# Embedding lookup, pairwise dot products and a three-layer MLP per batch

A Trainium2 kernel in raw Bass, and a series of changes to it. Each change is traced through the code, then its result is given.

The kernel processes a batch of 512 in four tiles of 128 rows, each engine running its own instruction stream and meeting the others only through semaphores. Six fields are looked up by one-hot matmuls over tables split into three BF16 parts, and the other twenty by indirect DMA; the tensor engine transposes the gathered rows and the dense row into `tr_ps`, and the scalar and vector engines copy them into `xt`. Per tile, four sets of gram matmuls alternate between two `gram_ps` buffers, the scalar and vector engines copy their quadrants into `gram_sb`, and `dve.transpose` turns that into `pairs` and increments `pairs_ready`. Both engines then copy rectangles of `pairs` into `packed`, whose last eight columns were zeroed at the start, and the tensor engine transposes `packed` back and runs the three layers. `act_ps` and `dve_ps` keep the two engines' PSUM reads in separate banks during that last part.

## The inputs

The reference program's inputs, by name, type and shape:

~~~text
r_dense_x: float32 [512, 128]
ids: int32 [512, 26]
tbl_0: float32 [1000, 128]
tbl_1: float32 [1250, 128]
tbl_2: float32 [1250, 128]
tbl_3: float32 [12500, 128]
tbl_4: float32 [1000, 128]
tbl_5: float32 [1250, 128]
tbl_6: float32 [12500, 128]
tbl_7: float32 [1000, 128]
tbl_8: float32 [125000, 128]
tbl_9: float32 [1250, 128]
tbl_10: float32 [1250, 128]
tbl_11: float32 [1000, 128]
tbl_12: float32 [1000, 128]
tbl_13: float32 [1000, 128]
tbl_14: float32 [1250, 128]
tbl_15: float32 [1000, 128]
tbl_16: float32 [12500, 128]
tbl_17: float32 [1000, 128]
tbl_18: float32 [12500, 128]
tbl_19: float32 [12500, 128]
tbl_20: float32 [1250, 128]
tbl_21: float32 [1250, 128]
tbl_22: float32 [12500, 128]
tbl_23: float32 [1000, 128]
tbl_24: float32 [1250, 128]
tbl_25: float32 [12500, 128]
W_top1: float32 [479, 512]
b_top1: float32 [512]
W_top2: float32 [512, 256]
b_top2: float32 [256]
W_top3: float32 [256, 1]
~~~

## The kernel

This version passes the check below.

~~~python
from contextlib import ExitStack
import numpy as np
import concourse.bass as bass
from concourse import mybir
P = 128
B = 512
D = 128
N_FIELDS = 26
N_SLOTS = 27
N1, N2 = 512, 256
TILES = B // P
Q = 4
G = P // Q
PAD = 32
ONEHOT = [0, 4, 7, 11, 12, 13]
OH_CHUNKS = 8
OH_K = 1000 // OH_CHUNKS
GATHERED = [f for f in range(N_FIELDS) if f not in ONEHOT]
NG = len(GATHERED)
NO = len(ONEHOT)
SLOT_FIELD = [N_FIELDS] + GATHERED + ONEHOT
NT = -(-(NG + 1) // 4)
NJ = N_SLOTS - 1
SETS = 4
SET_G = G // SETS
RECTS = [(1, 2)] + [(j, 3) for j in range(3, N_SLOTS, 3)]
NC = 3
def rect_at(r):
    return sum(nj * (j0 + nj - 1) for j0, nj in RECTS[:r])
N_PACKED = rect_at(len(RECTS))
assert N_PACKED <= NC * P
ACT_RECTS = [8, 7]
ALU = mybir.AluOpType
ACT = mybir.ActivationFunctionType
F32 = mybir.dt.float32
F16 = mybir.dt.float16
BF16 = mybir.dt.bfloat16
I32 = mybir.dt.int32
def tower(nc, dense, ids, ids_by_field, tables, w1_pairs, w1_dense, b1, w2, b2, w3, out):
    with ExitStack() as ctx:
        def sb(name, shape, dt=F32):
            return ctx.enter_context(nc.sbuf_tensor(name, shape, dt))
        def psum(name, shape):
            return ctx.enter_context(nc.psum_tensor(name, shape, F32))
        def sem(name):
            return ctx.enter_context(nc.semaphore(name))
        ids_sb = sb("ids_sb", [P, TILES, N_FIELDS], I32)
        dense_sb = sb("dense_sb", [P, TILES, D])
        rows = sb("rows", [P, TILES, NG, D])
        xt = sb("xt", [P, TILES, P, PAD])
        dense_t = sb("dense_t", [P, TILES, P])
        gram_sb = sb("gram_sb", [P, NJ, G])
        pairs = sb("pairs", [P, NJ, PAD])
        packed = sb("packed", [P, NC * P])
        pairs_t = sb("pairs_t", [P, NC, P])
        h1 = sb("h1", [P, N1 // P, P])
        h2 = sb("h2", [P, N2 // P, P])
        y_sb = sb("y_sb", [P, TILES])
        w1p_sb = sb("w1p_sb", [P, NC, N1])
        w1d_sb = sb("w1d_sb", [P, N1])
        w2_sb = sb("w2_sb", [P, N1 // P, N2])
        w3_sb = sb("w3_sb", [P, N2 // P])
        b1_sb = sb("b1_sb", [P, N1 // P])
        b2_sb = sb("b2_sb", [P, N2 // P])
        ident = sb("ident", [P, P])
        row_of = sb("row_of", [P, OH_CHUNKS], I32)
        row_f = sb("row_f", [P, OH_CHUNKS])
        id_rows = sb("id_rows", [P, NO, B], I32)
        id16 = sb("id16", [P, 2, B], F16)
        onehot = sb("onehot", [P, 2, OH_CHUNKS, B], BF16)
        table = sb("table", [P, 3, OH_CHUNKS, D])
        rest = sb("rest", [P, 2, OH_CHUNKS, D])
        low = sb("low", [P, 2, OH_CHUNKS, D], BF16)
        tr_ps = [psum(f"tr_ps{i}", [P, 4, P]) for i in range(2)]
        gram_ps = [psum(f"gram_ps{i}", [P, 2, 512]) for i in range(2)]
        act_ps = psum("act_ps", [P, 512])
        dve_ps = psum("dve_ps", [P, 512])
        pick_ps = [act_ps, dve_ps]
        ids_in = sem("ids_in")
        dense_in = sem("dense_in")
        weights_in = sem("weights_in")
        id_rows_in = sem("id_rows_in")
        table_in = [sem(f"table_in{i}") for i in range(3)]
        gathered = [[sem(f"gathered{t}_{n}") for n in range(NT)] for t in range(TILES)]
        ident_zero = sem("ident_zero")
        consts = sem("consts")
        row_ready = sem("row_ready")
        pad_zero = sem("pad_zero")
        id16_ready = sem("id16_ready")
        rest_ready = sem("rest_ready")
        picks_ready = sem("picks_ready")
        pick_done = sem("pick_done")
        pick_out = sem("pick_out")
        tr_ready = sem("tr_ready")
        tr_out_dve = sem("tr_out_dve")
        tr_out_act = sem("tr_out_act")
        gram_ready = sem("gram_ready")
        gram_out_dve = sem("gram_out_dve")
        gram_out_act = sem("gram_out_act")
        pairs_ready = sem("pairs_ready")
        packed_dve = sem("packed_dve")
        packed_act = sem("packed_act")
        back_ready = sem("back_ready")
        back_out_dve = sem("back_out_dve")
        back_out_act = sem("back_out_act")
        h1_ready = sem("h1_ready")
        h1_out_dve = sem("h1_out_dve")
        h1_out_act = sem("h1_out_act")
        h2_ready = sem("h2_ready")
        h2_out_dve = sem("h2_out_dve")
        h2_out_act = sem("h2_out_act")
        y_ready = sem("y_ready")
        y_out = sem("y_out")
        stored = sem("stored")
        block = ctx.enter_context(nc.Block())
        def bank_slots(n):
            return range(4 * n, min(4 * n + 4, NG + 1))
        def gram_block(s, q):
            return gram_sb[PAD * q:PAD * (q + 1), :, s * SET_G:(s + 1) * SET_G].rearrange("i j (b g) -> i j b g", b=2)
        def gram_block_ps(s, q):
            v = gram_ps[s % 2][PAD * q:PAD * (q + 1), :, 0:4 * Q * NJ].rearrange("i b (g n) -> i b g n", g=4)
            return v[:, :, :, q * NJ:(q + 1) * NJ].rearrange("i b g j -> i j b g")
        def high_half(ap):
            v = ap.bitcast(BF16)
            return v.rearrange("p c (d h) -> p c d h", h=2)[:, :, :, 1]
        def group_order(bank, w):
            return bank[:, 0:w, :].rearrange("d s (q g) -> d g q s", q=Q)
        def tile_slots(t, n):
            w = len(bank_slots(n))
            return xt[:, t, :, 4 * n:4 * n + w].rearrange("d (g q) s -> d g q s", q=Q)
        def rect(r):
            j0, nj = RECTS[r]
            ni = j0 + nj - 1
            to = packed[:, rect_at(r):rect_at(r) + nj * ni].rearrange("p (j i) -> p j i", j=nj)
            return to, pairs[:, j0 - 1:j0 - 1 + nj, 0:ni]
        @block.sync
        def _(sp):
            sp.dma_start(ids_sb[:], ids.rearrange("(p t) f -> p t f", t=TILES)).then_inc(ids_in, 16)
            for o in range(NO):
                if o == 0:
                    sp.dma_start(id_rows[0:OH_K], ids_by_field.rearrange("(a o) b -> a o b", a=1)
                                 .to_broadcast([OH_K, NO, B])).then_inc(id_rows_in, 16)
                if o >= 3:
                    sp.wait_ge(pick_done, o - 2)
                sp.dma_start(table[0:OH_K, o % 3], tables[ONEHOT[o]].rearrange("(p c) d -> p c d", c=OH_CHUNKS)
                             ).then_inc(table_in[o % 3], 16)
                if o == 0:
                    sp.dma_start(dense_sb[:], dense.rearrange("(p t) d -> p t d", t=TILES)).then_inc(dense_in, 16)
            sp.wait_ge(y_out, TILES)
            sp.dma_start(out.rearrange("(p t) o -> p (t o)", t=TILES), y_sb[:]).then_inc(stored, 16)
            sp.wait_ge(stored, 16)
        @block.gpsimd
        def _(pool):
            pool.memset(ident[:], 0.0).then_inc(ident_zero, 1)
            pool.iota(row_of[:], pattern=[[1, OH_CHUNKS]], base=0, channel_multiplier=OH_CHUNKS).then_inc(row_ready, 1)
            pool.wait_ge(ident_zero, 1)
            pool.affine_select(out=ident[:], in_=ident[:], compare_op=ALU.not_equal, fill=1.0, base=0,
                               pattern=[[-1, P]], channel_multiplier=1).then_inc(consts, 1)
            pool.wait_ge(ids_in, 16)
            for t in range(TILES):
                for s in range(1, NG + 1):
                    f = SLOT_FIELD[s]
                    pool.indirect_dma_start(rows[:, t, s - 1, :], None, tables[f],
                                            bass.IndirectOffsetOnAxis(ids_sb[:, t, f:f + 1], 0)
                                            ).then_inc(gathered[t][s // 4], 16)
        @block.scalar
        def _(act):
            act.dma_start(w1p_sb[:], w1_pairs).then_inc(weights_in, 16)
            act.dma_start(w1d_sb[:], w1_dense).then_inc(weights_in, 16)
            act.dma_start(w2_sb[:], w2.rearrange("(c k) n -> k c n", k=P)).then_inc(weights_in, 16)
            act.dma_start(w3_sb[:], w3).then_inc(weights_in, 16)
            act.dma_start(b1_sb[:], b1).then_inc(weights_in, 16)
            act.dma_start(b2_sb[:], b2).then_inc(weights_in, 16)
            for o in range(NO):
                act.wait_ge(pick_done, o + 1)
                act.activation(xt[:, :, :, NG + 1 + o], pick_ps[o % 2][:].rearrange("d (t p) -> d t p", t=TILES),
                               ACT.Copy).then_inc(pick_out, 1)
            act.wait_ge(weights_in, 96)
            with act.Fori(0, TILES) as t:
                for n in range(1, NT, 2):
                    w = len(bank_slots(n))
                    act.wait_ge(tr_ready, t * NT + (n + 1))
                    act.activation(tile_slots(t, n), group_order(tr_ps[1], w), ACT.Copy).then_inc(tr_out_act, 1)
                act.wait_ge(pairs_ready, t)
                for s in range(SETS):
                    act.wait_ge(gram_ready, t * SETS + (s + 1))
                    for q in (0, 1):
                        last = act.activation(gram_block(s, q), gram_block_ps(s, q), ACT.Copy)
                    last.then_inc(gram_out_act, 1)
                act.wait_ge(pairs_ready, t + 1)
                for r in ACT_RECTS:
                    last = act.activation(*rect(r), ACT.Copy)
                last.then_inc(packed_act, 1)
                act.wait_ge(back_ready, t + 1)
                act.activation(pairs_t[:, 0, :], act_ps[:, 0:P], ACT.Copy).then_inc(back_out_act, 1)
                act.wait_ge(h1_ready, t + 1)
                for m in (0, 1):
                    last = act.activation(h1[:, m, :], act_ps[:, m * P:(m + 1) * P], ACT.Relu, bias=b1_sb[:, m:m + 1])
                last.then_inc(h1_out_act, 1)
                act.wait_ge(h2_ready, t + 1)
                act.activation(h2[:, 0, :], act_ps[:, 0:P], ACT.Relu, bias=b2_sb[:, 0:1]).then_inc(h2_out_act, 1)
        @block.vector
        def _(dve):
            dve.memset(xt[:, :, :, N_SLOTS:PAD].rearrange("d t p s -> d (t p) s"), 0.0)
            dve.memset(packed[:, N_PACKED:], 0.0).then_inc(pad_zero, 1)
            dve.wait_ge(row_ready, 1)
            dve.tensor_copy(row_f[:], row_of[:]).then_inc(row_ready, 1)
            dve.wait_ge(row_ready, 2)
            dve.wait_ge(id_rows_in, 16)
            for o in range(NO):
                b = o % 2
                if o >= 2:
                    dve.wait_ge(pick_done, o - 1)
                dve.tensor_copy(id16[0:OH_K, b], id_rows[0:OH_K, o]).then_inc(id16_ready, 1)
                dve.wait_ge(table_in[o % 3], 16 * (o // 3 + 1))
                dve.tensor_tensor(rest[0:OH_K, b], table[0:OH_K, o % 3], high_half(table[0:OH_K, o % 3]),
                                  ALU.subtract).then_inc(rest_ready, 1)
                dve.wait_ge(id16_ready, o + 1)
                for c in range(OH_CHUNKS):
                    dve.tensor_scalar(onehot[0:OH_K, b, c], id16[0:OH_K, b], row_f[0:OH_K, c:c + 1], None,
                                      ALU.is_equal)
                dve.wait_ge(rest_ready, o + 1)
                dve.tensor_tensor(low[0:OH_K, b], rest[0:OH_K, b], high_half(rest[0:OH_K, b]),
                                  ALU.subtract).then_inc(picks_ready, 1)
            dve.wait_ge(weights_in, 96)
            with dve.Fori(0, TILES) as t:
                for n in range(0, NT, 2):
                    w = len(bank_slots(n))
                    dve.wait_ge(tr_ready, t * NT + (n + 1))
                    if n == 0:
                        dve.tensor_copy(dense_t[:, t, :], tr_ps[0][:, 0, :])
                    dve.tensor_copy(tile_slots(t, n), group_order(tr_ps[0], w)).then_inc(tr_out_dve, 1)
                for s in range(SETS):
                    dve.wait_ge(gram_ready, t * SETS + (s + 1))
                    for q in (2, 3):
                        last = dve.tensor_copy(gram_block(s, q), gram_block_ps(s, q))
                    last.then_inc(gram_out_dve, 1)
                dve.wait_ge(gram_out_act, t * SETS + SETS)
                dve.wait_ge(gram_out_dve, t * SETS + SETS)
                dve.transpose(pairs[:].rearrange("p j i -> p (j i)"), gram_sb[:].rearrange("p j g -> p (j g)")
                              ).then_inc(pairs_ready, 1)
                dve.wait_ge(pairs_ready, t + 1)
                for r in range(len(RECTS)):
                    if r not in ACT_RECTS:
                        last = dve.tensor_copy(*rect(r))
                last.then_inc(packed_dve, 1)
                dve.wait_ge(back_ready, t + 1)
                dve.tensor_copy(pairs_t[:, 1:NC, :], dve_ps[:, 0:(NC - 1) * P]).then_inc(back_out_dve, 1)
                dve.wait_ge(h1_ready, t + 1)
                for m in (2, 3):
                    last = dve.tensor_scalar(h1[:, m, :], dve_ps[:, (m - 2) * P:(m - 1) * P], b1_sb[:, m:m + 1], 0.0,
                                             ALU.add, ALU.max)
                last.then_inc(h1_out_dve, 1)
                dve.wait_ge(h2_ready, t + 1)
                dve.tensor_scalar(h2[:, 1, :], dve_ps[:, 0:P], b2_sb[:, 1:2], 0.0,
                                  ALU.add, ALU.max).then_inc(h2_out_dve, 1)
                dve.wait_ge(y_ready, t + 1)
                dve.tensor_copy(y_sb[:, bass.ds(t, 1)], dve_ps[:, 0:1]).then_inc(y_out, 1)
        @block.tensor
        def _(pe):
            for o in range(NO):
                b = o % 2
                pe.wait_ge(picks_ready, o + 1)
                if o >= 2:
                    pe.wait_ge(pick_out, o - 1)
                for c in range(OH_CHUNKS):
                    parts = (high_half(table[0:OH_K, o % 3]), high_half(rest[0:OH_K, b]), low[0:OH_K, b])
                    for k, part in enumerate(parts):
                        last = pe.matmul(pick_ps[b][:], part[:, c, :], onehot[0:OH_K, b, c, :],
                                         start=(c == 0 and k == 0), stop=(c == OH_CHUNKS - 1 and k == 2))
                last.then_inc(pick_done, 1)
            pe.wait_ge(consts, 1)
            pe.wait_ge(dense_in, 16)
            for t in range(TILES):
                for n in range(NT):
                    pe.wait_ge(gathered[t][n], 16 * len([s for s in bank_slots(n) if s]))
                    before = t * ((NT + 1) // 2) + n // 2 if n % 2 == 0 else t * (NT // 2) + n // 2
                    if before:
                        pe.wait_ge(tr_out_dve if n % 2 == 0 else tr_out_act, before)
                    for s in bank_slots(n):
                        src = rows[:, t, s - 1, :] if s else dense_sb[:, t, :]
                        last = pe.transpose(tr_ps[n % 2][:, s % 4, :], src, ident[:])
                    last.then_inc(tr_ready, 1)
                pe.wait_ge(tr_out_dve, (t + 1) * ((NT + 1) // 2))
                pe.wait_ge(tr_out_act, (t + 1) * (NT // 2))
                if t == 0:
                    pe.wait_ge(pad_zero, 1)
                    pe.wait_ge(pick_out, NO)
                for s in range(SETS):
                    n = t * SETS + s
                    if n >= 2:
                        pe.wait_ge(gram_out_act, n - 1)
                        pe.wait_ge(gram_out_dve, n - 1)
                    for k in range(SET_G):
                        g = s * SET_G + k
                        group = xt[:, t, Q * g:Q * (g + 1), :]
                        last = pe.matmul(gram_ps[s % 2][:, k // 4, (k % 4) * Q * NJ:(k % 4 + 1) * Q * NJ],
                                         group, group[:, :, 1:N_SLOTS], start=True, stop=True)
                    last.then_inc(gram_ready, 1)
                pe.wait_ge(packed_act, t + 1)
                pe.wait_ge(packed_dve, t + 1)
                for c in range(NC):
                    last = pe.transpose(dve_ps[:, (c - 1) * P:c * P] if c else act_ps[:, 0:P], packed[:, c * P:(c + 1) * P], ident[:])
                last.then_inc(back_ready, 1)
                pe.wait_ge(back_out_act, t + 1)
                pe.wait_ge(back_out_dve, t + 1)
                if t == 0:
                    pe.wait_ge(weights_in, 96)
                for m in range(N1 // P):
                    dst = (act_ps if m < 2 else dve_ps)[:, m % 2 * P:(m % 2 + 1) * P]
                    pe.matmul(dst, w1d_sb[:, m * P:(m + 1) * P], dense_t[:, t, :], start=True, stop=False)
                    for c in range(NC):
                        last = pe.matmul(dst, w1p_sb[:, c, m * P:(m + 1) * P], pairs_t[:, c, :],
                                         start=False, stop=(c == NC - 1))
                last.then_inc(h1_ready, 1)
                pe.wait_ge(h1_out_act, t + 1)
                pe.wait_ge(h1_out_dve, t + 1)
                for m in range(N2 // P):
                    for c in range(N1 // P):
                        last = pe.matmul((act_ps, dve_ps)[m][:, 0:P], w2_sb[:, c, m * P:(m + 1) * P], h1[:, c, :],
                                         start=(c == 0), stop=(c == N1 // P - 1))
                last.then_inc(h2_ready, 1)
                pe.wait_ge(h2_out_act, t + 1)
                pe.wait_ge(h2_out_dve, t + 1)
                for c in range(N2 // P):
                    last = pe.matmul(dve_ps[:, 0:1], h2[:, c, :], w3_sb[:, c:c + 1], start=(c == 0),
                                     stop=(c == N2 // P - 1))
                last.then_inc(y_ready, 1)
def pair_row(i, j):
    a, b = sorted((SLOT_FIELD[i], SLOT_FIELD[j]))
    return a * (2 * N_SLOTS - a - 1) // 2 + (b - a - 1)
def kernel(**inputs):
    import concourse.bacc as bacc
    from concourse.bass_utils import run_bass_kernel_spmd as run
    a = {k: np.ascontiguousarray(v) for k, v in inputs.items()}
    w1 = a["W_top1"]
    n_pairs = N_SLOTS * (N_SLOTS - 1) // 2
    w1_pairs = np.zeros((P, NC, N1), w1.dtype)
    for r, (j0, nj) in enumerate(RECTS):
        for j in range(j0, j0 + nj):
            for i in range(j):
                c, k = divmod(rect_at(r) + (j - j0) * (j0 + nj - 1) + i, P)
                w1_pairs[k, c] = w1[pair_row(i, j)]
    laid = {
        "dense": a["r_dense_x"],
        "ids": a["ids"],
        "ids_by_field": np.ascontiguousarray(
            a["ids"].reshape(Q, G, TILES, N_FIELDS).transpose(3, 2, 1, 0).reshape(N_FIELDS, B)[ONEHOT]),
        "w1_pairs": w1_pairs,
        "w1_dense": np.ascontiguousarray(w1[n_pairs:]),
        "b1": np.ascontiguousarray(a["b_top1"].reshape(N1 // P, P).T),
        "w2": a["W_top2"],
        "b2": np.ascontiguousarray(a["b_top2"].reshape(N2 // P, P).T),
        "w3": np.ascontiguousarray(a["W_top3"].reshape(N2 // P, P).T),
    }
    for f in range(N_FIELDS):
        laid[f"table{f}"] = a[f"tbl_{f}"]
    nc = bacc.Bacc("TRN2", target_bir_lowering=False, num_devices=1)
    ap = {k: nc.dram_tensor(k, v.shape, mybir.dt.from_np(v.dtype), kind="ExternalInput").ap() for k, v in laid.items()}
    out = nc.dram_tensor("y", (B, 1), F32, kind="ExternalOutput").ap()
    tower(nc, ap["dense"], ap["ids"], ap["ids_by_field"], [ap[f"table{f}"] for f in range(N_FIELDS)],
          ap["w1_pairs"], ap["w1_dense"], ap["b1"], ap["w2"], ap["b2"], ap["w3"], out)
    return run(nc, [laid], core_ids=[0]).results[0]["y"]
~~~

## The check

Each version is built for the chip and then run in the instruction-level simulator with its race detector on. The run must end, and the outputs must be finite and agree with the reference within bounds. A version can fail by a data race (a PSUM bank conflict among them), a semaphore race, a deadlock, NaN or inf, wrong values, a read of memory that it has not written, or a refusal by the build. The simulator fills memory that was never written with NaN and refuses most reads of bytes that still belong to an earlier tile.

## Change 1, to the kernel above

~~~diff
--- before.py
+++ after.py
@@ -181,13 +181,13 @@
                     w = len(bank_slots(n))
                     act.wait_ge(tr_ready, t * NT + (n + 1))
                     act.activation(tile_slots(t, n), group_order(tr_ps[1], w), ACT.Copy).then_inc(tr_out_act, 1)
-                act.wait_ge(pairs_ready, t)
+                act.wait_ge(pairs_ready, t + 1)
                 for s in range(SETS):
                     act.wait_ge(gram_ready, t * SETS + (s + 1))
                     for q in (0, 1):
                         last = act.activation(gram_block(s, q), gram_block_ps(s, q), ACT.Copy)
                     last.then_inc(gram_out_act, 1)
-                act.wait_ge(pairs_ready, t + 1)
+                act.wait_ge(pairs_ready, t + 2)
                 for r in ACT_RECTS:
                     last = act.activation(*rect(r), ACT.Copy)
                 last.then_inc(packed_act, 1)
@@ -201,8 +201,8 @@
                 act.activation(h2[:, 0, :], act_ps[:, 0:P], ACT.Relu, bias=b2_sb[:, 0:1]).then_inc(h2_out_act, 1)
         @block.vector
         def _(dve):
-            dve.memset(xt[:, :, :, N_SLOTS:PAD].rearrange("d t p s -> d (t p) s"), 0.0)
-            dve.memset(packed[:, N_PACKED:], 0.0).then_inc(pad_zero, 1)
+            dve.memset(xt[:, :, :, N_SLOTS:PAD].rearrange("d t p s -> d (t p) s"), 0.0).then_inc(pad_zero, 1)
+            dve.memset(packed[:, N_PACKED:], 0.0).then_inc(pairs_ready, 1)
             dve.wait_ge(row_ready, 1)
             dve.tensor_copy(row_f[:], row_of[:]).then_inc(row_ready, 1)
             dve.wait_ge(row_ready, 2)
@@ -239,7 +239,7 @@
                 dve.wait_ge(gram_out_dve, t * SETS + SETS)
                 dve.transpose(pairs[:].rearrange("p j i -> p (j i)"), gram_sb[:].rearrange("p j g -> p (j g)")
                               ).then_inc(pairs_ready, 1)
-                dve.wait_ge(pairs_ready, t + 1)
+                dve.wait_ge(pairs_ready, t + 2)
                 for r in range(len(RECTS)):
                     if r not in ACT_RECTS:
                         last = dve.tensor_copy(*rect(r))
~~~

The change moves the `pad_zero` increment from the `packed` memset to the `xt` memset, makes the `packed` memset increment `pairs_ready`, and raises every wait on `pairs_ready` by one. Two things are to be checked: whether the zeroed tail of `packed` is complete before the tensor engine transposes it, and whether each raised wait on `pairs_ready` is reached exactly when the `dve.transpose` it stands for has finished.

The memset over `packed[:, N_PACKED:]` zeroes columns 376 to 383 and now increments `pairs_ready`. The tensor engine transposes `packed` after `pe.wait_ge(packed_act, t + 1)` and `pe.wait_ge(packed_dve, t + 1)`. Each of those counts is raised only beyond a wait for `pairs_ready` at `t + 2`. In tile 0 that is 2, the memset plus one `dve.transpose`, so the tail is zero before it is read. The `xt` padding that the gram matmuls read is covered by `pad_zero`, now on its own memset.

The memset and the transposes of tiles 0 to t make exactly t + 2 increments. The next transpose cannot supply one early, because it waits for `gram_out_act` increments that the scalar engine issues after its own `t + 2` wait. The earlier scalar wait, `t + 1`, stands for the memset and t transposes: in tile 0 the memset alone meets it, and later the previous transpose has read `gram_sb`. Every wait can be met, and none is met early.

Verdict: it passes the check.

Result: the version passed the check.

## Change 2, on top of change 1

~~~diff
--- before.py
+++ after.py
@@ -239,7 +239,7 @@
                 dve.wait_ge(gram_out_dve, t * SETS + SETS)
                 dve.transpose(pairs[:].rearrange("p j i -> p (j i)"), gram_sb[:].rearrange("p j g -> p (j g)")
                               ).then_inc(pairs_ready, 1)
-                dve.wait_ge(pairs_ready, t + 2)
+                dve.wait_ge(pairs_ready, t + 1)
                 for r in range(len(RECTS)):
                     if r not in ACT_RECTS:
                         last = dve.tensor_copy(*rect(r))
~~~

The change lowers the vector engine's wait on `pairs_ready` after `dve.transpose` from `t + 2` to `t + 1`, while the `packed` memset still increments that semaphore. Two things are to be checked: whether the vector engine's `rect` copies read `pairs` only after the same tile's `dve.transpose` has written it, and whether the zeroed tail of `packed` is still ordered before the tensor engine's read.

`pairs_ready` receives one increment from the `packed` memset and one from each `dve.transpose`. In tile 0 the memset has already made it 1: the scalar engine waits for that 1 before its gram copies, and the vector engine waits for those copies through `gram_out_act`. `dve.wait_ge(pairs_ready, t + 1)` asks for 1, so it passes while the transpose just issued is still running. In tile t the memset and t earlier transposes meet it in the same way.

The next instruction, the copy of `rect(0)`, reads `pairs[:, 0:2, 0:2]`, which that transpose writes. Only issue order stands between them. The Trainium skill's page "VectorE: DVE Perf Modes" states that the drain between two vector operations does not make a same-engine read-after-write safe, so this read races with the write.

The zeroed tail stays ordered: `packed_act` is raised beyond `act.wait_ge(pairs_ready, t + 2)`, which needs the memset, and the tensor engine awaits `packed_act`. The race on `pairs` decides.

Verdict: it fails with a data race.

Result: the version failed with a data race.

~~~text
RaceCondition: Single-core race (core 0)
READ(pairs) without proper synchronization with prior op WRITE(pairs) which is DVE instruction #82, but this READ is only synchronized with DVE instructions through #81.
Prior Instruction I-580 : DVE StreamTranspose wait:S[gram_out_dve]>=R[DVE_tmp_573] out=[dt.float32@pairs_set:[[832, 128], [1, 832]]] in=[dt.float32@gram_sb_set:[[832, 128], [1, 832]]]  update:S[pairs_ready]++1
Current Instruction I-584 : DVE TensorCopy wait:S[pairs_ready]>=R[DVE_tmp_581] out=[dt.float32@packed_set:[[384, 128], [1, 4]]] in=[dt.float32@pairs_set:[[832, 128], [32, 2], [1, 2]]] 
~~~

## Change 3, on top of change 1

~~~diff
--- before.py
+++ after.py
@@ -187,7 +187,7 @@
                     for q in (0, 1):
                         last = act.activation(gram_block(s, q), gram_block_ps(s, q), ACT.Copy)
                     last.then_inc(gram_out_act, 1)
-                act.wait_ge(pairs_ready, t + 2)
+                act.wait_ge(pairs_ready, t + 1)
                 for r in ACT_RECTS:
                     last = act.activation(*rect(r), ACT.Copy)
                 last.then_inc(packed_act, 1)
~~~

The change lowers the scalar engine's wait on `pairs_ready` before its `ACT_RECTS` copies from `t + 2` to `t + 1`, the same value it awaits before its `gram_sb` copies. Two things are to be checked: whether the next tile's `dve.transpose` overwrites `pairs` only after those copies have read it, and whether those copies start only after the current tile's `dve.transpose` has written `pairs`.

The last of the `ACT_RECTS` copies increments `packed_act`. The tensor engine awaits `packed_act` at `t + 1` before the transposes that raise `back_ready`, and the vector engine awaits `back_ready` at `t + 1` before it enters the next tile. The Trainium skill's page "PSUM — Partial Sum Buffer" calls the scalar engine's queue strict FIFO, so the first copy is covered too. The next tile's `dve.transpose` therefore overwrites `pairs` after these reads.

In tile 0 the memset brings `pairs_ready` to 1, and the wait before the gram copies consumes that fact. The lowered wait asks for the same 1 and holds nothing back. Meanwhile `dve.transpose` waits for `gram_out_act` at 4, and the fourth increment comes from the scalar engine's last gram copy. Directly behind that copy the scalar engine runs `rect(8)`, reading `pairs[:, 23:26, 0:26]`, while the transpose has at most just been permitted to start. `dve.transpose` is the writer of `pairs` and this is its first pass, so the copy reads bytes that have never been written.

Verdict: it reads memory that it has not written, or goes out of bounds.

Result: the version read memory that it had not written, or went out of bounds.

~~~text
RuntimeError: Attempt to read data for sbuf tensor pairs (id: 12) accessed memory that's uninitialized
~~~

## Change 4, to the kernel above

~~~diff
--- before.py
+++ after.py
@@ -239,7 +239,7 @@
                 dve.wait_ge(gram_out_dve, t * SETS + SETS)
                 dve.transpose(pairs[:].rearrange("p j i -> p (j i)"), gram_sb[:].rearrange("p j g -> p (j g)")
                               ).then_inc(pairs_ready, 1)
-                dve.wait_ge(pairs_ready, t + 1)
+                dve.wait_ge(pairs_ready, t + 2)
                 for r in range(len(RECTS)):
                     if r not in ACT_RECTS:
                         last = dve.tensor_copy(*rect(r))
~~~

The change raises the vector engine's wait on `pairs_ready`, placed between `dve.transpose` and the `rect` copies, from `t + 1` to `t + 2`. Two things are to be checked: whether the increments of `pairs_ready` issued before that wait add up to `t + 2` in every tile, and whether `packed_dve` reaches the count that the tensor engine awaits before it transposes `packed`.

Here `pairs_ready` is incremented by `dve.transpose`, once per tile, while the `packed` memset increments `pad_zero`. After the transpose of tile 0 the count is 1. The next line, `dve.wait_ge(pairs_ready, t + 2)`, asks for 2. The second increment belongs to the transpose of tile 1, which the vector engine issues only in its next trip, behind this very wait. The engine is waiting for itself.

The `rect` copies and their `last.then_inc(packed_dve, 1)` stand behind the same wait, so `packed_dve` stays 0. The scalar engine's own wait asks for `t + 1`, which is 1, so it copies its two rectangles, raises `packed_act` to 1 and stops at `act.wait_ge(back_ready, t + 1)`. The tensor engine passes `packed_act` and stops at `pe.wait_ge(packed_dve, t + 1)`, so it never raises `back_ready`. The sync engine waits for `y_out` at 4, which the vector engine would raise. The scalar, tensor and sync engines end up behind the vector engine's wait, a deadlock in the first tile.

Verdict: it deadlocks.

Result: the version deadlocked.

~~~text
DeadlockException: Deadlock detected!
simulate(): machine quiescent with 22 timeline(s) still parked — deadlock:
  core 0 I-1221: parked on SemWait { wait: SyncWait { sync_type: semaphore, id: 96, ant_name: Some("barrier_Pool_Activation_PE_DVE_SP_gather"), wait_mode: sem_ge_imm, wait_value: Some(4), wait_reg: None }, receive_overhead_ns: 8 }
  core 0 I-405: parked on SemWait { wait: SyncWait { sync_type: semaphore, id: 149, ant_name: Some("back_ready"), wait_mode: sem_ge_reg, wait_value: None, wait_reg: Some("Activation_tmp_399") }, receive_overhead_ns: 8 }
  core 0 I-407: parked on DeviceAcquire { device: Engine { engine: Activation, component: WAIT_STAGE }, role: OTHER, parts: DeviceParts { mask: 65535, mode: 0 } }
[cut]
~~~

## Change 5, to the kernel above

~~~diff
--- before.py
+++ after.py
@@ -181,7 +181,7 @@
                     w = len(bank_slots(n))
                     act.wait_ge(tr_ready, t * NT + (n + 1))
                     act.activation(tile_slots(t, n), group_order(tr_ps[1], w), ACT.Copy).then_inc(tr_out_act, 1)
-                act.wait_ge(pairs_ready, t)
+                act.wait_ge(pairs_ready, t + 1)
                 for s in range(SETS):
                     act.wait_ge(gram_ready, t * SETS + (s + 1))
                     for q in (0, 1):
~~~

The change raises the scalar engine's wait on `pairs_ready` before its copies into `gram_sb` from `t` to `t + 1`. Two things are to be checked: whether `gram_sb` is overwritten only after the previous tile's `dve.transpose` has read it, and whether the `dve.transpose` that brings `pairs_ready` to `t + 1` can run without the `gram_out_act` increments that follow this wait.

The transposes of tiles 0 to t − 1 supply t increments of `pairs_ready`. A wait for `t + 1` includes all of them, so no copy can overwrite `gram_sb` before the previous tile's transpose has read it. The wait also asks for one increment more, and that one comes from the transpose of tile t itself.

In tile 0 the tensor engine fills sets 0 and 1 without waiting for `gram_out_act`, since `n >= 2` is false, and `gram_ready` reaches 2. For set 2 it waits for `gram_out_act` at 1. The scalar engine stands at `act.wait_ge(pairs_ready, t + 1)`, needing 1 while the count is 0, and its first `gram_out_act` increment lies behind that wait. The vector engine copies its halves of sets 0 and 1, then waits for `gram_ready` at 3. Its transpose lies behind that loop and behind `dve.wait_ge(gram_out_act, t * SETS + SETS)`, which needs 4. The scalar engine waits for the vector engine, that for the tensor engine, and that for the scalar engine: a deadlock.

Verdict: it deadlocks.

Result: the version deadlocked.

~~~text
DeadlockException: Deadlock detected!
simulate(): machine quiescent with 7 timeline(s) still parked — deadlock:
  Core 0: ACT waits for DVE, DVE waits for PE, PE waits for ACT.
  The program has branches, so an instruction said to be still to come may never run.
  Core 0: ACT is stuck at I-1225 (FusedRegOps, just before kernel.py:188): pairs_ready (Sem146) is 0 and must be >= 1. DVE I-578 (StreamTranspose, kernel.py:240) would add 1, but comes 6 instructions after I-569, where DVE is stuck.
  Core 0: DVE is stuck at I-569 (TensorCopy, kernel.py:236): gram_ready (Sem143) is 2 and must be >= 3. PE I-820 (Matmult, kernel.py:297) would add 1, but comes 8 instructions after I-812, where PE is stuck; 13 more instructions would add to it.
[cut]
~~~

## Change 6, on top of change 1

~~~diff
--- before.py
+++ after.py
@@ -181,7 +181,7 @@
                     w = len(bank_slots(n))
                     act.wait_ge(tr_ready, t * NT + (n + 1))
                     act.activation(tile_slots(t, n), group_order(tr_ps[1], w), ACT.Copy).then_inc(tr_out_act, 1)
-                act.wait_ge(pairs_ready, t + 1)
+                act.wait_ge(pairs_ready, t)
                 for s in range(SETS):
                     act.wait_ge(gram_ready, t * SETS + (s + 1))
                     for q in (0, 1):
~~~

The change lowers the scalar engine's wait on `pairs_ready` before its copies into `gram_sb` from `t + 1` to `t`, while the `packed` memset still contributes one increment. Two things are to be checked: whether the scalar engine has waited for the previous tile's `dve.transpose` before it overwrites `gram_sb`, and whether its `ACT_RECTS` copies still follow the current tile's write of `pairs`.

The wait before the gram copies now asks for `t`, which the memset and the transposes of tiles 0 to t − 2 already supply. It no longer covers the transpose of tile t − 1. In tile t − 1, however, the scalar engine passed `act.wait_ge(pairs_ready, t + 2)` with that tile's index, a count of t + 1. That count needs the memset and the transposes of tiles 0 to t − 1, and the scalar engine reaches tile t only beyond that wait. The previous transpose has therefore read `gram_sb` before the copies overwrite it. In tile 0 the wait asks for 0, and `gram_sb` holds nothing that an earlier tile needs.

The wait before the `ACT_RECTS` copies keeps `t + 2`. One increment comes from the memset and t + 1 from the transposes of tiles 0 to t. The transpose of tile t + 1 cannot fill in, since it awaits `gram_out_act` increments issued after these copies. Tile t's write of `pairs` is therefore complete when they read it.

Verdict: it passes the check.

Result: the version passed the check.

## Change 7, to the kernel above

~~~diff
--- before.py
+++ after.py
@@ -73,9 +73,10 @@
         low = sb("low", [P, 2, OH_CHUNKS, D], BF16)
         tr_ps = [psum(f"tr_ps{i}", [P, 4, P]) for i in range(2)]
         gram_ps = [psum(f"gram_ps{i}", [P, 2, 512]) for i in range(2)]
-        act_ps = psum("act_ps", [P, 512])
-        dve_ps = psum("dve_ps", [P, 512])
-        pick_ps = [act_ps, dve_ps]
+        h1_ps = psum("h1_ps", [P, 512])
+        mix_ps = psum("mix_ps", [P, 512])
+        y_ps = h1_ps
+        pick_ps = [h1_ps, mix_ps]
         ids_in = sem("ids_in")
         dense_in = sem("dense_in")
         weights_in = sem("weights_in")
@@ -192,13 +193,13 @@
                     last = act.activation(*rect(r), ACT.Copy)
                 last.then_inc(packed_act, 1)
                 act.wait_ge(back_ready, t + 1)
-                act.activation(pairs_t[:, 0, :], act_ps[:, 0:P], ACT.Copy).then_inc(back_out_act, 1)
+                act.activation(pairs_t[:, 0, :], mix_ps[:, 0:P], ACT.Copy).then_inc(back_out_act, 1)
                 act.wait_ge(h1_ready, t + 1)
                 for m in (0, 1):
-                    last = act.activation(h1[:, m, :], act_ps[:, m * P:(m + 1) * P], ACT.Relu, bias=b1_sb[:, m:m + 1])
+                    last = act.activation(h1[:, m, :], h1_ps[:, m * P:(m + 1) * P], ACT.Relu, bias=b1_sb[:, m:m + 1])
                 last.then_inc(h1_out_act, 1)
                 act.wait_ge(h2_ready, t + 1)
-                act.activation(h2[:, 0, :], act_ps[:, 0:P], ACT.Relu, bias=b2_sb[:, 0:1]).then_inc(h2_out_act, 1)
+                act.activation(h2[:, 0, :], mix_ps[:, 0:P], ACT.Relu, bias=b2_sb[:, 0:1]).then_inc(h2_out_act, 1)
         @block.vector
         def _(dve):
             dve.memset(xt[:, :, :, N_SLOTS:PAD].rearrange("d t p s -> d (t p) s"), 0.0)
@@ -245,17 +246,17 @@
                         last = dve.tensor_copy(*rect(r))
                 last.then_inc(packed_dve, 1)
                 dve.wait_ge(back_ready, t + 1)
-                dve.tensor_copy(pairs_t[:, 1:NC, :], dve_ps[:, 0:(NC - 1) * P]).then_inc(back_out_dve, 1)
+                dve.tensor_copy(pairs_t[:, 1:NC, :], mix_ps[:, P:NC * P]).then_inc(back_out_dve, 1)
                 dve.wait_ge(h1_ready, t + 1)
                 for m in (2, 3):
-                    last = dve.tensor_scalar(h1[:, m, :], dve_ps[:, (m - 2) * P:(m - 1) * P], b1_sb[:, m:m + 1], 0.0,
+                    last = dve.tensor_scalar(h1[:, m, :], h1_ps[:, m * P:(m + 1) * P], b1_sb[:, m:m + 1], 0.0,
                                              ALU.add, ALU.max)
                 last.then_inc(h1_out_dve, 1)
                 dve.wait_ge(h2_ready, t + 1)
-                dve.tensor_scalar(h2[:, 1, :], dve_ps[:, 0:P], b2_sb[:, 1:2], 0.0,
+                dve.tensor_scalar(h2[:, 1, :], mix_ps[:, P:2 * P], b2_sb[:, 1:2], 0.0,
                                   ALU.add, ALU.max).then_inc(h2_out_dve, 1)
                 dve.wait_ge(y_ready, t + 1)
-                dve.tensor_copy(y_sb[:, bass.ds(t, 1)], dve_ps[:, 0:1]).then_inc(y_out, 1)
+                dve.tensor_copy(y_sb[:, bass.ds(t, 1)], y_ps[:, 0:1]).then_inc(y_out, 1)
         @block.tensor
         def _(pe):
             for o in range(NO):
@@ -300,14 +301,16 @@
                 pe.wait_ge(packed_act, t + 1)
                 pe.wait_ge(packed_dve, t + 1)
                 for c in range(NC):
-                    last = pe.transpose(dve_ps[:, (c - 1) * P:c * P] if c else act_ps[:, 0:P], packed[:, c * P:(c + 1) * P], ident[:])
+                    last = pe.transpose(mix_ps[:, c * P:(c + 1) * P], packed[:, c * P:(c + 1) * P], ident[:])
                 last.then_inc(back_ready, 1)
                 pe.wait_ge(back_out_act, t + 1)
                 pe.wait_ge(back_out_dve, t + 1)
                 if t == 0:
                     pe.wait_ge(weights_in, 96)
+                else:
+                    pe.wait_ge(y_out, t)
                 for m in range(N1 // P):
-                    dst = (act_ps if m < 2 else dve_ps)[:, m % 2 * P:(m % 2 + 1) * P]
+                    dst = h1_ps[:, m * P:(m + 1) * P]
                     pe.matmul(dst, w1d_sb[:, m * P:(m + 1) * P], dense_t[:, t, :], start=True, stop=False)
                     for c in range(NC):
                         last = pe.matmul(dst, w1p_sb[:, c, m * P:(m + 1) * P], pairs_t[:, c, :],
@@ -317,13 +320,13 @@
                 pe.wait_ge(h1_out_dve, t + 1)
                 for m in range(N2 // P):
                     for c in range(N1 // P):
-                        last = pe.matmul((act_ps, dve_ps)[m][:, 0:P], w2_sb[:, c, m * P:(m + 1) * P], h1[:, c, :],
+                        last = pe.matmul(mix_ps[:, m * P:(m + 1) * P], w2_sb[:, c, m * P:(m + 1) * P], h1[:, c, :],
                                          start=(c == 0), stop=(c == N1 // P - 1))
                 last.then_inc(h2_ready, 1)
                 pe.wait_ge(h2_out_act, t + 1)
                 pe.wait_ge(h2_out_dve, t + 1)
                 for c in range(N2 // P):
-                    last = pe.matmul(dve_ps[:, 0:1], h2[:, c, :], w3_sb[:, c:c + 1], start=(c == 0),
+                    last = pe.matmul(y_ps[:, 0:1], h2[:, c, :], w3_sb[:, c:c + 1], start=(c == 0),
                                      stop=(c == N2 // P - 1))
                 last.then_inc(y_ready, 1)
 def pair_row(i, j):
~~~

The change replaces `act_ps` and `dve_ps` with `h1_ps` for the first layer and `y_ps`, and `mix_ps` for the back transposes and second layer, and adds a wait on `y_out`. Two things are to be checked: whether the scalar and vector engines' reads that now share a bank proceed without conflict, and whether each reuse of `h1_ps` and `mix_ps` follows the last read of their earlier contents.

`mix_ps` is `[P, 512]` in F32, 2048 bytes per partition, which is one PSUM bank. The three back transposes write its columns 0 to 383 and raise `back_ready`. The scalar engine waits for `back_ready` at `t + 1` and reads `mix_ps[:, 0:P]`. The vector engine waits for the same count and reads `mix_ps[:, P:NC * P]`. Both cover all 128 partitions, and one increment releases both, with no semaphore ordering one after the other. The Trainium skill's page "PSUM — Partial Sum Buffer" states that two engines may not access one bank in the same quadrant at once, two reads of disjoint columns included. These reads conflict.

The reads after `h1_ready` in `h1_ps` and after `h2_ready` in `mix_ps` share the fault, but come later in the tile.

Reuse is ordered: `pe.wait_ge(y_out, t)` guards `h1_ps` across tiles, the `h1_out` waits guard it before `y_ps`, and the `back_out` and `h2_out` waits guard `mix_ps`. The unordered reads of one bank decide.

Verdict: it fails with a data race.

Result: the version failed with a data race.

~~~text
PsumBankConflict: PSUM bank conflict (core 0): Activation READ(mix_ps) and the earlier DVE READ(mix_ps) both use PSUM bank 7, partitions 0-31, and nothing orders them: the earlier instruction is DVE instruction #90 and engine Activation is only synchronized with DVE instructions through #89. Two engines may not access one 2048-byte PSUM bank within the same 32-partition quadrant at the same time, reads included and whether or not their bytes overlap (here partitions 0-127 on DVE and 0-127 on Activation): the bank is one single-ported RAM per partition and the hardware does not arbitrate. On trn2 the NEFF runs to completion and NRT reports TRAINIUM_NC_ERROR_TYPE_PSUM_COLLISION (NRT_EXEC_COMPLETED_WITH_ERR, code 1004), a colliding read can return corrupted data and a colliding Activation or DVE write is mostly dropped; measured for every pairing of a PE write, an Activation read or write and a DVE read or write in one block, clean across quadrants and across banks. Order the two with a semaphore wait, or put them on different banks. (neuron-cc's scheduler fences such pairs, in a pass concourse does not run; Tile serializes the accesses to each PSUM bank.)
[cut]
~~~
